# A change to a kernel

A Trainium2 kernel in raw Bass. Each change is traced through the code before it is run; then its result is given, and at the end why.

## The inputs

The reference program's inputs, by name, type and shape:

~~~text
x: float32 [3125, 256]
src: int32 [50000]
dst: int32 [50000]
edge_attr_2: float32 [50000, 2]
edge_type_2: int32 [50000]
L0_gnn_W_forward: float32 [64, 256]
L0_gnn_W_reverse: float32 [64, 256]
L0_gnn_attn_forward: float32 [1, 4, 64]
L0_mix_Wq: float32 [256, 256]
L0_mix_Wkv: float32 [512, 256]
L0_mix_Wproj: float32 [256, 256]
L0_mix_bproj: float32 [256]
L0_ffn_router_w1: float32 [256, 128]
L0_ffn_router_b1: float32 [128]
L0_ffn_router_w2: float32 [128, 6]
L0_ffn_router_b2: float32 [6]
L0_ffn_expert_w1: float32 [6, 256, 256]
L0_ffn_expert_b1: float32 [6, 256]
L0_ffn_expert_w2: float32 [6, 256, 256]
L0_ffn_expert_b2: float32 [6, 256]
L0_ffn_expert_w3: float32 [6, 256, 256]
L0_ffn_expert_b3: float32 [6, 256]
L1_gnn_Wq: float32 [256, 256]
L1_gnn_bq: float32 [256]
L1_gnn_Wk: float32 [256, 256]
L1_gnn_bk: float32 [256]
L1_gnn_Wv: float32 [256, 256]
L1_gnn_bv: float32 [256]
L1_gnn_Wo: float32 [256, 256]
L1_gnn_bo: float32 [256]
L1_mix_W_qkv: float32 [256, 384]
L1_mix_W_out: float32 [128, 256]
L1_mix_b_out: float32 [256]
L1_ffn_attention_mask: float32 [8, 1, 1, 128]
L1_ffn_wr: float32 [256, 1]
L1_ffn_br: float32 [1]
L1_ffn_w1: float32 [256, 1024]
L1_ffn_b1: float32 [1024]
L1_ffn_w2: float32 [1024, 256]
L1_ffn_b2: float32 [256]
L2_gnn_W_rel: float32 [2, 256, 256]
L2_gnn_b_rel: float32 [2, 256]
L2_gnn_W_ih: float32 [1024, 256]
L2_gnn_b_ih: float32 [1024]
L2_gnn_b_hh: float32 [1024]
L2_gnn_W1: float32 [128, 256]
L2_gnn_b1: float32 [128]
L2_gnn_W2: float32 [128, 128]
L2_gnn_b2: float32 [128]
L2_gnn_W3: float32 [256, 128]
L2_gnn_b3: float32 [256]
L2_mix_Wqkv: float32 [256, 768]
L2_mix_Wout: float32 [256, 256]
L2_mix_gamma: float32 [256]
L2_ffn_router_w: float32 [8, 256]
L2_ffn_w1: float32 [8, 256, 256]
L2_ffn_b1: float32 [8, 256]
L2_ffn_w2: float32 [8, 256, 256]
L2_ffn_b2: float32 [8, 256]
L3_gnn_W1: float32 [256, 256]
L3_gnn_a_src1: float32 [4, 64]
L3_gnn_a_dst1: float32 [4, 64]
L3_gnn_b1: float32 [256]
L3_gnn_W2: float32 [256, 256]
L3_gnn_a_src2: float32 [1, 256]
L3_gnn_a_dst2: float32 [1, 256]
L3_gnn_b2: float32 [256]
L3_mix_Wq: float32 [256, 256]
L3_mix_Wk: float32 [256, 256]
L3_mix_Wv: float32 [256, 256]
L3_mix_Wm: float32 [256, 256]
L3_mix_W1: float32 [512, 512]
L3_mix_W2: float32 [512, 256]
L3_mix_g1: float32 [256]
L3_mix_b1: float32 [256]
L3_mix_g2: float32 [256]
L3_mix_b2: float32 [256]
L3_ffn_gate_w: float32 [256, 8]
L3_ffn_gate_b: float32 [8]
L3_ffn_w1: float32 [8, 256, 1024]
L3_ffn_b1: float32 [8, 1024]
L3_ffn_w2: float32 [8, 1024, 256]
L3_ffn_b2: float32 [8, 256]
~~~

## The kernel

This version passes the check below. Parts that the changes do not touch are left out, as marked.

~~~python
from contextlib import ExitStack, contextmanager
import numpy as np
import concourse.bass as bass
from concourse import mybir
F32 = mybir.dt.float32
BF16 = mybir.dt.bfloat16
I32 = mybir.dt.int32
U32 = mybir.dt.uint32
ALU = mybir.AluOpType
ACT = mybir.ActivationFunctionType
X = mybir.AxisListType.X
DVE_ONLY = [mybir.EngineType.DVE]
PE_ONLY = [mybir.EngineType.PE]
ds = bass.ds
P = 128
N = 3125
NT = -(-N // P)
NP = NT * P
# ... lines 19 to 21 left out
CW = 400
NC = NP // CW
# ... lines 24 to 34 left out
class Chain:
    def __init__(self, eng, sem):
        self.eng, self.sem, self.base, self.k = eng, sem, 0, 0
    def __call__(self, ins, meanwhile=None):
        self.k += 1
        ins.then_inc(self.sem, 1)
        if meanwhile:
            meanwhile()
        self.eng.wait_ge(self.sem, self.base + self.k)
    def note(self, ins):
        self.k += 1
        ins.then_inc(self.sem, 1)
    @contextmanager
    def loop(self, count, per):
        start = self.base + self.k
        with self.eng.Fori(0, count) as i:
            self.base, self.k = (i * per + start if per else start), 0
            yield i
            assert self.k == per, f"the turn links {self.k} instructions, not {per}"
        self.base, self.k = start + count * per, 0
class Kit:
    def __init__(self, nc, dram):
        self.nc, self.dram, self.loads = nc, dram, 0
class Stage:
    def __init__(self, kit, name):
        self.kit, self.nc, self.name = kit, kit.nc, name
        self.ctx, self.sems = ExitStack(), []
    def __enter__(self):
        return self
    def sb(self, name, shape, dt=F32):
        return self.ctx.enter_context(self.nc.sbuf_tensor(f"{self.name}_{name}", shape, dt))
    def ps(self, name, shape, dt=F32):
        return self.ctx.enter_context(self.nc.psum_tensor(f"{self.name}_{name}", shape, dt))
    def sem(self, name):
        s = self.nc.alloc_semaphore(f"{self.name}_{name}")
        self.sems.append(s)
        return s
# ... lines 72 to 76 left out
def bcast(ap, n, at):
    shape = list(ap.shape)
    shape.insert(at, n)
    return ap.unsqueeze(at).to_broadcast(shape)
def rank_edges(kit, name, orders, room):
    nc, dram = kit.nc, kit.dram
# ... lines 83 to 106 left out
        after = s.sb("after", [P, NT])
# ... lines 108 to 130 left out
        loaded, blanked, blank_set, dve_chain = (s.sem(n) for n in ("loaded", "blanked", "blank_set", "dve_chain"))
# ... lines 132 to 385 left out
def scatter_slots(pool, order, scattered, placed=None):
# ... lines 387 to 416 left out
        through = s.sb("through", [1, ST])
# ... lines 418 to 422 left out
        loaded, keyed, copied, rowed, turned, walled, stored, chain = (
            s.sem(n) for n in ("loaded", "keyed", "copied", "rowed", "turned", "walled", "stored", "chain"))
# ... lines 425 to 491 left out
def sum_pass(kit, name, order, row_table, acc, guest):
    nc = kit.nc
    F = row_table.shape[1]
    RING = 4
    buckets = order["buckets"]
    with Stage(kit, name) as s:
# ... lines 498 to 502 left out
        loaded, apart, hotted, summed, merged = (s.sem(n) for n in ("loaded", "apart", "hotted", "summed", "merged"))
# ... lines 504 to 508 left out
        with nc.Block() as block:
# ... lines 510 to 526 left out
            def _(pe):
                units = beside.tensor(pe)
# ... lines 529 to 537 left out
            def _(act):
                act.wait_ge(loaded, 32)
                units = beside.scalar(act)
                def hots(n):
                    if n >= RING:
                        act.wait_ge(summed, (n - RING + 1) * SB)
                    for k in range(SB):
                        ins = nc.scalar.activation(hot[:, n % RING, k, :], kit.iota[:], ACT.Abs, scale=-1.0,
                                                   bias=lo[:, n * SB + k:n * SB + k + 1])
                    ins.then_inc(apart, 1)
                    act.wait_ge(apart, n + 1)
                    nc.scalar.activation(hot[:, n % RING], hot[:, n % RING], ACT.Relu, scale=-1.0,
                                         bias=kit.ones[:, 0:1]).then_inc(hotted, 1)
# ... lines 551 to 557 left out
            def _(dve):
                units = beside.vector(dve)
# ... lines 560 to 571 left out
class SoftmaxMix:
    SOFT, KEYS, CONTEXT = NT + 2, 2 * NC + 1, NT + 1
    UNITS = SOFT + KEYS + 1 + CONTEXT + 1 + NC + 1
    def __init__(self, kit, s, xn, wq, wk, wv, wo, q_t, k, scale):
        self.kit, self.nc = kit, kit.nc
        self.xn, self.wq, self.wk, self.wv, self.wo, self.q_t, self.k, self.scale = xn, wq, wk, wv, wo, q_t, k, scale
        self.top, self.total = s.sb("mix_top", [P, 2, 8]), s.sb("mix_total", [P, 2])
        work = s.sb("mix_work", [P, 4 * CW])
        self.shifted, self.e = (work[:, 2 * D * j:2 * D * (j + 1)].rearrange("p (u d) -> p u d", u=2) for j in range(2))
        self.neg, self.inv = s.sb("mix_neg", [P, 2]), s.sb("mix_inv", [P, 2])
        self.kv = work[:, 0:4 * D].rearrange("p (u d) -> p u d", u=2)
        self.a = work[:].rearrange("p (u f n) -> p u f n", u=2, f=2)
        self.ctx = s.sb("mix_ctx", [P, 2, P])
        self.ps_in, self.ps_out = s.ps("mix_ps_in", [P, 2, 512]), s.ps("mix_ps_out", [P, 2, 512])
        self.asked, self.lowered, self.raised, self.divided, self.turned, self.q_kept = (
            s.sem(f"mix_{n}") for n in ("asked", "lowered", "raised", "divided", "turned", "q_kept"))
        self.key_made, self.key_kept, self.topped, self.keys_soft, self.totalled = (
            s.sem(f"mix_{n}") for n in ("key_made", "key_kept", "topped", "keys_soft", "totalled"))
        self.rowed, self.row_kept, self.added, self.scaled, self.chain = (
            s.sem(f"mix_{n}") for n in ("rowed", "row_kept", "added", "scaled", "chain"))
        self.passed, self.passed_kept, self.made, self.out_kept = (
            s.sem(f"mix_{n}") for n in ("passed", "passed_kept", "made", "out_kept"))
    def nodes(self, t):
        return slice(t * P, (t + 1) * P)
    def chunk(self, c):
        return slice(c * CW, (c + 1) * CW)
    def tensor(self, pe):
        nc, kit = self.nc, self.kit
# ... lines 600 to 713 left out
    def vector(self, dve):
        nc, kit = self.nc, self.kit
        link = Chain(dve, self.chain)
# ... lines 717 to 738 left out
        dve.wait_ge(self.key_kept, 2 * NC)
# ... lines 740 to 750 left out
        for h in range(2):
            v.tensor_scalar(self.ctx[:, h, :], self.ctx[:, h, :], self.scale, None, ALU.mult).then_inc(self.scaled, 1)
        dve.sem_inc(self.out_kept, 2)
        yield
        for i in range(NC + 1):
            if i >= 1:
                c = i - 1
                for o in range(2):
                    dve.wait_ge(self.made, 2 * c + (o + 1))
                    v.tensor_copy(self.k[:, o, self.chunk(c)], self.ps_out[:, o, 0:CW]).then_inc(self.out_kept, 1)
            yield
class LinearMix:
    HEADS, GROUP = 8, 2
    ROWS = HEADS * GROUP
    PAD = HEADS * (GROUP - 1)
    TILES, TURNS = NT + 2, NC // GROUP
    UNITS = TILES + 3 + TURNS * (4 * GROUP + 4 + 2 * GROUP)
    def __init__(self, kit, s, xn, weights, floor, plus, shrink, dst, add):
        self.kit, self.nc, self.xn, self.dst = kit, kit.nc, xn, dst
        self.sources = [kit.dram[n] for n in weights]
        self.buffers = [s.sb(f"mix_{n}", list(kit.dram[n].shape)) for n in weights]
        self.wq, self.wk, self.wv, self.wo, self.spread = self.buffers[0:5]
        self.floor, self.plus, self.shrink = floor, plus, shrink
        self.bias = self.buffers[5] if add else None
        power, krow, vrow = (s.sb(f"mix_{n}", [P, 2, w]) for n, w in (("power", CW), ("krow", D), ("vrow", D)))
        self.power, self.krow, self.vrow = power, krow, vrow
        self.inv, self.joint, self.ctx_t = power[0:self.ROWS, 0, :], krow, vrow[:, :, 0:P]
        self.q = s.sb("mix_q", [P, 2, self.GROUP * CW])
        self.den = s.sb("mix_den", [P, 2, self.PAD + self.ROWS])
        self.ps = [s.ps(f"mix_ps{j}", [P, 512]) for j in range(3)]
        self.weights_in, self.asked, self.lowered, self.raised, self.q_done = (
            s.sem(f"mix_{n}") for n in ("weights_in", "asked", "lowered", "raised", "q_done"))
        self.rowed, self.kept, self.v_kept, self.added, self.masked = (
            s.sem(f"mix_{n}") for n in ("rowed", "kept", "v_kept", "added", "masked"))
        self.joined, self.joint_kept, self.counted, self.inverted, self.spreads, self.divided = (
            s.sem(f"mix_{n}") for n in ("joined", "joint_kept", "counted", "inverted", "spreads", "divided"))
        self.made, self.out_done, self.chain = (s.sem(f"mix_{n}") for n in ("made", "out_done", "chain"))
# ... lines 788 to 791 left out
    def sync(self, sp):
        for to, frm in zip(self.buffers, self.sources):
            sp.dma_start(to[:], frm).then_inc(self.weights_in, 16)
        sp.wait_ge(self.weights_in, 16 * len(self.buffers))
    def tensor(self, pe):
        nc, kit, ps, G = self.nc, self.kit, self.ps, self.GROUP
        pe.wait_ge(self.weights_in, 16 * len(self.buffers))
        for i in range(self.TILES):
            if i >= 2:
# ... lines 801 to 804 left out
                for h in range(2):
                    nc.tensor.matmul(ps[2][:, h * P:(h + 1) * P], self.vrow[0:n, t % 2, h * P:(h + 1) * P],
                                     self.krow[0:n, t % 2, h * P:(h + 1) * P], start=t == 0 and h == 0, stop=t == NT - 1,
                                     skip_group_check=True)
# ... lines 809 to 828 left out
        for g in range(self.TURNS):
# ... lines 830 to 845 left out
            if g:
                pe.wait_ge(self.inverted, g)
# ... lines 848 to 855 left out
            for j in range(2 * G):
                c, h = j // 2, j % 2
                pe.wait_ge(self.inverted, g + 1)
# ... lines 859 to 864 left out
            for c in range(G):
# ... lines 866 to 868 left out
                for o in range(2):
# ... lines 870 to 872 left out
                    ins.then_inc(self.made, 1)
                yield
                yield
    def scalar(self, act):
        nc, ps, G = self.nc, self.ps, self.GROUP
        def power(j, u, got, n):
            to = self.power[:, u, 0:n]
            nc.scalar.activation(to, got, ACT.Relu, scale=-1.0).then_inc(self.lowered, 1)
            act.wait_ge(self.lowered, j + 1)
            nc.scalar.activation(to, to, ACT.Exp, scale=-1.0).then_inc(self.raised, 1)
        for i in range(self.TILES):
            if i < NT:
                act.wait_ge(self.rowed, i + 1)
                if i >= 2:
                    act.wait_ge(self.kept, i - 1)
                    act.wait_ge(self.added, i - 1)
                nc.scalar.copy(self.vrow[:, i % 2, :], ps[i % 2][:, D:2 * D]).then_inc(self.v_kept, 1)
                power(i, i % 2, ps[i % 2][:, 0:D], D)
            yield
        yield
        yield
        for h in range(2):
            act.wait_ge(self.joined, h + 1)
            nc.scalar.copy(self.joint[:, h, :], ps[h][:, 0:D]).then_inc(self.joint_kept, 1)
        yield
        for g in range(self.TURNS):
            for j in range(2 * G):
                n = 2 * G * g + j
                act.wait_ge(self.asked, n + 1)
                if j >= 2:
                    act.wait_ge(self.q_done, n - 1)
                power(NT + n, j % 2, ps[j % 2][:, 0:CW], CW)
                yield
            for _ in range(2 * G + 4 + 2 * G):
                yield
    def vector(self, dve):
        nc, kit, ps, G = self.nc, self.kit, self.ps, self.GROUP
        link = Chain(dve, self.chain)
# ... lines 911 to 932 left out
        for g in range(self.TURNS):
# ... lines 934 to 943 left out
            v.reciprocal(self.inv, self.inv).then_inc(self.inverted, 1)
# ... lines 945 to 951 left out
                yield
            yield
            for c in range(G):
                for o in range(2):
                    dve.wait_ge(self.made, done + 2 * c + o + 1)
                    to = self.at(self.dst, o, G * g + c)
                    if self.bias is not None:
                        v.scalar_tensor_tensor(out=to, in0=ps[o][:, 0:CW], scalar=self.bias[:, o:o + 1], in1=to, op0=ALU.add,
                                               op1=ALU.add).then_inc(self.out_done, 1)
                    else:
# ... lines 962 to 967 stand in the diff
    W = V + 1
    F = H * W
    M = F + H
    R = SB * H
    KW = D if kind == "dot" else 0
    keyed = kind != "dual"
    RW = row_table.shape[1]
    RWS = RW if kind == "dual" else KW + M
    LAG = 1 if kind == "dot" else 2
    RING = LAG + 2
# ... lines 978 to 980 left out
    HALF = RW // 2
    act_heads = {"dual": 3, "dot": 0, "add": 2 if H > 1 else 1}[kind]
    buckets = order["buckets"]
# ... lines 984 to 986 left out
    KEYS = RING * H
    with Stage(kit, name) as s:
# ... lines 989 to 1009 left out
        if kind == "dual":
            dirs = s.sb("dirs", [P, 2, ST])
            msg = s.sb("msg", [P, 2, SB, HALF])
# ... lines 1013 to 1027 left out
        loaded, hotted, columns_hot, expanded, used = (
            s.sem(n) for n in ("loaded", "hotted", "columns_hot", "expanded", "used"))
# ... lines 1030 to 1033 left out
        weighed_act, weighed_dve, summed, merged, rescaled, raised, apart, chain = (
            s.sem(n) for n in ("weighed_act", "weighed_dve", "summed", "merged", "rescaled", "raised", "apart", "chain"))
# ... lines 1036 to 1051 left out
        with nc.Block() as block:
            @block.sync
            def _(sp):
                n = 3
                sp.dma_start(index[:], order["other"]).then_inc(loaded, 16)
                sp.dma_start(lo[:], order["lo"]).then_inc(loaded, 16)
                sp.dma_start(last[:], order["last"]).then_inc(loaded, 16)
                if kind == "dual":
                    sp.dma_start(dirs[:], order["dirs"]).then_inc(loaded, 16)
                if beside:
                    beside.sync(sp)
                for n in range(NB):
# ... lines 1064 to 1071 left out
                    for h in range(H):
                        sp.dma_start(wall[h * SB:(h + 1) * SB, b, :],
                                     order["walls"][n * SB:(n + 1) * SB, :]).then_inc(walled[b], 16)
                    sp.dma_start(chain_wall[:, b, 0:H * SEQ],
                                 order["chains"][n:n + 1, 0:H, :].rearrange("n h c -> n (h c)")).then_inc(walled[b], 16)
            @block.gpsimd
            def _(pool):
                pool.wait_ge(loaded, 64 if kind == "dual" else 48)
                for n in range(NB):
                    if n >= RING and kind == "dual":
                        pool.wait_ge(used, n - RING + 1)
                    for k in range(SB):
                        t = n * SB + k
                        if n >= RING and kind != "dual":
                            pool.wait_ge(summed, (n - RING) * SB + k + 1)
# ... lines 1087 to 1090 left out
            def _(dve):
                link = Chain(dve, chain)
                v = nc.vector
                units = beside.vector(dve) if beside else None
# ... lines 1095 to 1143 left out
                def chain_maxima(n, c):
# ... lines 1145 to 1158 left out
                    v.scalar_tensor_tensor(out=fall[:], in0=carried, scalar=chain_wall[:, b, 1:2], in1=top[:, :, 1],
                                           op0=ALU.add, op1=ALU.subtract).then_inc(chained, 1)
# ... lines 1161 to 1167 left out
                def lower(n, c):
# ... lines 1169 to 1171 left out
                    v.tensor_tensor(shifted[:], score, ps_a[:, BACK:BACK + R], ALU.subtract).then_inc(lowered, 1)
                    v.tensor_tensor(values(c)[:, :, F:M], by_head(ps_a[:, BACK:BACK + R]), bcast(last[:, ds(n * SB, SB)], H, 2),
                                    ALU.mult).then_inc(listed, 1)
                def weigh(n, c):
# ... lines 1176 to 1180 left out
                    src = bcast(msg[:, c % 2, :, 0:V], H - act_heads, 2) if kind == "dual" else out
                    v.tensor_tensor(out, src, scale, ALU.mult).then_inc(weighed_dve, 1)
                def rescale(n, c, r):
# ... lines 1184 to 1188 left out
                    v.tensor_tensor(a, a, bcast(ps_c[:, at_:at_ + H], W, 2), ALU.mult).then_inc(rescaled, 1)
                def merge(n, c, r, tiles):
                    for k in tiles:
                        dve.wait_ge(summed, n * SB + (k + 1))
# ... lines 1193 to 1245 left out
            def _(pe):
                units = beside.tensor(pe) if beside else None
# ... lines 1248 to 1359 left out
            def _(act):
                units = beside.scalar(act) if beside else None
                def hots(n, c):
# ... lines 1363 to 1365 left out
                    for k in range(SB):
                        ins = nc.scalar.activation(hot[:, c % RING, k, :], kit.iota[:], ACT.Abs, scale=-1.0,
                                                   bias=lo[:, ds(n * SB + k, 1)])
                    ins.then_inc(apart, 1)
                    act.wait_ge(apart, n + 1)
                    nc.scalar.activation(hot[:, c % RING], hot[:, c % RING], ACT.Relu, scale=-1.0,
                                         bias=kit.ones[:, 0:1]).then_inc(hotted, 1)
# ... lines 1373 to 1390 left out
                def weigh(n, c):
# ... lines 1392 to 1394 left out
                    for k in range(SB):
                        for h in range(act_heads):
                            out = parts(c)[:, k, h, 0:V]
                            src = msg[:, c % 2, k, 0:V] if kind == "dual" else out
# ... lines 1399 to 1422 left out
def layernorm(kit, name, src, dst, gamma=None, beta=None, add_to=None):
# ... lines 1424 to 1426 left out
    with Stage(kit, name) as s:
        square = s.sb("square", [P, 2, 2, CW])
        root = s.sb("root", [NC, CW])
        scaled = s.sb("scaled", [P, 2, CW])
# ... lines 1431 to 1433 left out
        averaged, centred, squared, spread, rooted, inverted, sent, normed, chain = (
            s.sem(n) for n in ("averaged", "centred", "squared", "spread", "rooted", "inverted", "sent", "normed", "chain"))
        def chunk(y, c):
            return y[:, :, c * CW:(c + 1) * CW]
        with nc.Block() as block:
            @block.tensor
            def _(pe):
                def mean(c):
# ... lines 1442 to 1475 left out
            def _(dve):
# ... lines 1477 to 1485 left out
                for c in range(NC):
                    dve.wait_ge(sent, c + 1)
                    by = ps_root[:, c % 4, 0:CW]
# ... lines 1489 to 1498 left out
class Layer:
    def __init__(self, w, src, dst, bias=None, func="linear", add=False, blocks=None, scale=1.0,
                 floor=0.0, plus=0.0, other=None, diagonal=False):
        self.diagonal = diagonal
        self.floor, self.plus, self.other = floor, plus, other
        self.w, self.src, self.dst, self.bias, self.func, self.add = w, src, dst, bias, func, add
        self.ins = sum(x.shape[1] for x in (src if isinstance(src, tuple) else (src,)))
        self.outs = blocks or w.shape[2] // P
        self.scale = scale
        self.dve = isinstance(func, str)
def bank_free(j, n):
    return j + 1 if j >= 4 else j + 4 * ((n - 1 - j) // 4) + 5 - n
def layers(kit, name, stack, loads=(), last=None):
# ... lines 1512 to 1520 left out
        loaded, made_act, taken_act, made_dve, taken_dve, lowered, raised, chain = (
            s.sem(n) for n in ("loaded", "made_act", "taken_act", "made_dve", "taken_dve", "lowered", "raised", "chain"))
# ... lines 1523 to 1626 left out
def turn_rows(kit, name, rows, dst, add=False, bias=None):
# ... lines 1628 to 1681 left out
def rows_of(kit, name, groups, finish, sink=None, setup=None):
# ... lines 1683 to 1685 left out
        ps = [s.ps(f"ps{j}", [P, DEPTH, 512]) for j in range(len(groups))]
        made, taken, chain = (s.sem(n) for n in ("made", "taken", "chain"))
# ... lines 1688 to 1726 left out
def context(kit, name, ksrc, wk, vsrc, wv, halves, out, elu, den=None, col_scale=None, scale=1.0):
# ... lines 1728 to 1738 left out
        made, lowered, raised, taken, summed, chain, ready = (
            s.sem(n) for n in ("made", "lowered", "raised", "taken", "summed", "chain", "ready"))
# ... lines 1741 to 1828 left out
        maxed, raised, chain = s.sem("maxed"), s.sem("raised"), s.sem("chain")
# ... lines 1830 to 1852 left out
        ready, raised, chain = s.sem("ready"), s.sem("raised"), s.sem("chain")
# ... lines 1854 to 1897 left out
def experts(kit, name, xnt, x, weights, biases, last_bias, comb_t, func, to_scatter=None):
    nc = kit.nc
    EX = weights[0].shape[1]
    HB = weights[0].shape[3] // P
# ... lines 1902 to 1904 left out
        hidden = [s.sb(f"hidden{j}", [P, 2, HB, CW]) for j in range(hid)]
# ... lines 1906 to 1909 left out
        made, taken, gate_made, gated, result, added = (
            s.sem(n) for n in ("made", "taken", "gate_made", "gated", "result", "added"))
        scattered = [s.sem(f"scattered{b}") for b in range(4)]
        def chunk(n):
            return slice(n // EX * CW, (n // EX + 1) * CW)
# ... lines 1915 to 1998 left out
        ps = s.ps("ps", [P, 4, 4])
        loaded, made, placed = s.sem("loaded"), s.sem("made"), s.sem("placed")
# ... lines 2001 to 2021 left out
def finish_directed(kit, name, acc, out):
    nc = kit.nc
    H, V = 4, 65
# ... lines 2025 to 2034 left out
        maxed, turned, spread, fallen, raised, chain, all_max = (
            s.sem(n) for n in ("maxed", "turned", "spread", "fallen", "raised", "chain", "all_max"))
# ... lines 2037 to 2068 left out
def finish_softmax(kit, name, acc, heads, width, out, own_score=None, own_dram=None):
    nc = kit.nc
    H, V = heads, width
# ... lines 2072 to 2078 left out
        loaded, fallen, raised, chain = (s.sem(n) for n in ("loaded", "fallen", "raised", "chain"))
# ... lines 2080 to 2127 left out
        loaded, cleared, compared, counted, own, chain = (
            s.sem(n) for n in ("loaded", "cleared", "compared", "counted", "own", "chain"))
# ... lines 2130 to 2181 left out
def gates(kit, name, agg, w, bias, hn):
    nc = kit.nc
    with Stage(kit, name) as s:
# ... lines 2185 to 2187 left out
        ps = s.ps("ps", [P, 6, 512])
        b = s.sb("b", [P, 6])
        made, taken, celled, bent, out_done = (
            s.sem(n) for n in ("made", "taken", "celled", "bent", "out_done"))
        with nc.Block() as block:
# ... lines 2193 to 2202 left out
            def _(act):
                act.sem_inc(taken, 6)
                act.wait_ge(celled, 1)
                with act.Fori(0, NC) as c:
                    for o in range(6):
# ... lines 2208 to 2210 left out
                        nc.scalar.activation(gate[:, o, :], ps[:, o, 0:CW], ACT.Tanh if o in (2, 3) else ACT.Sigmoid,
                                             bias=b[:, o:o + 1]).then_inc(taken, 1)
# ... lines 2213 to 2230 left out
        lowered, raised, divided, chain = (s.sem(n) for n in ("lowered", "raised", "divided", "chain"))
# ... lines 2232 to 2288 left out
        loaded, ready, raised, chosen, counted, chain = (
            s.sem(n) for n in ("loaded", "ready", "raised", "chosen", "counted", "chain"))
# ... lines 2291 to 2344 left out
def move_rows(kit, name, rows, table, place, scatter, blank=None):
# ... lines 2346 to 2374 left out
def run_experts(kit, name, given, result):
    nc, dram = kit.nc, kit.dram
    HB = 8
    R = CAPT * P
    with Stage(kit, name) as s:
        w1 = s.sb("w1", [P, 2, 2, HB * P])
        w2 = s.sb("w2", [P, 2, HB, D])
        b1 = s.sb("b1", [P, 2, HB])
        b2 = s.sb("b2", [1, 2, D])
        got = s.sb("got", [P, 2, CAPT, D])
        got_t = s.sb("got_t", [P, 2, R])
        hidden = s.sb("hidden", [P, HB, R])
# ... lines 2387 to 2390 left out
        loaded = [s.sem(f"loaded{b}") for b in range(2)]
        stored = [s.sem(f"stored{b}") for b in range(2)]
        turned, copied, made, taken, summed, written = (
            s.sem(n) for n in ("turned", "copied", "made", "taken", "summed", "written"))
        with nc.Block() as block:
# ... lines 2396 to 2446 left out
            def _(act):
                act.sem_inc(taken, 4)
                with act.Fori(0, EXPERTS // 2) as i:
                    for b in range(2):
                        e = i * 2 + b
                        act.wait_ge(loaded[b], i * 80 + 80)
                        for o in range(HB):
                            act.wait_ge(made, e * HB + (o + 1))
                            nc.scalar.activation(hidden[:, o, :], ps_h[:, o % 4, 0:R], ACT.Relu,
                                                 bias=b1[:, b, o:o + 1]).then_inc(taken, 1)
# ... lines 2457 to 2481 left out
def constants(kit, ctx):
    nc = kit.nc
    kit.ident = ctx.enter_context(nc.sbuf_tensor("ident", [P, P], F32))
    kit.iota = ctx.enter_context(nc.sbuf_tensor("iota", [P, P], F32))
    kit.earlier = ctx.enter_context(nc.sbuf_tensor("earlier", [P, P], F32))
    kit.later = ctx.enter_context(nc.sbuf_tensor("later", [P, P], F32))
    kit.tile_no = ctx.enter_context(nc.sbuf_tensor("tile_no", [P, ST], F32))
    kit.ones = ctx.enter_context(nc.sbuf_tensor("ones", [P, P], F32))
    kit.mean = ctx.enter_context(nc.sbuf_tensor("mean", [P, P], F32))
    kit.mean_to = ctx.enter_context(nc.sbuf_tensor("mean_to", [P, NC, NC], F32))
    kit.node = ctx.enter_context(nc.sbuf_tensor("node", [P, 1], F32))
    kit.eps = ctx.enter_context(nc.sbuf_tensor("eps", [P, 1], F32))
    kit.heads = ctx.enter_context(nc.sbuf_tensor("heads", [P, P], F32))
    kit.pick = ctx.enter_context(nc.sbuf_tensor("pick", [P, 8, P], F32))
    with Stage(kit, "constants") as s:
        loaded, filled, cleared = s.sem("loaded"), s.sem("filled"), s.sem("cleared")
# ... lines 2498 to 2513 left out
def load(kit, name, pairs):
    nc = kit.nc
    with Stage(kit, name) as s:
        loaded = s.sem("loaded")
        with nc.Block() as block:
            @block.sync
            def _(sp):
                for to, frm in pairs:
                    sp.dma_start(to, frm).then_inc(loaded, 16)
# ... lines 2523 to 2530 left out
def add_in(kit, name, x, other, bias=None):
# ... lines 2532 to 2540 left out
def stretch(kit, name, x, gamma, beta):
    nc = kit.nc
    with Stage(kit, name) as s:
        with nc.Block() as block:
            @block.vector
            def _(dve):
                for f in range(2):
                    nc.vector.tensor_scalar(x[:, f, :], x[:, f, :], gamma[:, f:f + 1], beta[:, f:f + 1], ALU.mult,
                                            ALU.add)
# ... lines 2550 to 2570 left out
class Memory:
    def __init__(self, kit):
        self.kit, self.ctx = kit, ExitStack()
    def __enter__(self):
        return self
    def __call__(self, name, shape, dt=F32):
        return self.ctx.enter_context(self.kit.nc.sbuf_tensor(name, shape, dt))[:]
    def loaded(self, *names):
        d = self.kit.dram
        self.kit.loads += 1
        bufs = [self(f"{n}_sb{self.kit.loads}", list(d[n].shape)) for n in names]
        load(self.kit, f"load{self.kit.loads}", list(zip(bufs, (d[n] for n in names))))
        return bufs
    def spread(self, *names):
        d = self.kit.dram
        self.kit.loads += 1
        bufs = [self(f"{n}_sb{self.kit.loads}", [P, d[n].shape[1]]) for n in names]
        load(self.kit, f"load{self.kit.loads}",
             [(b, d[n].rearrange("o n -> (o n)").partition_broadcast(P)) for b, n in zip(bufs, names)])
        return bufs
    def __exit__(self, *e):
        self.ctx.close()
def node_rows(table, t, first=0):
    return table[ds(t * P + first, P), :]
def layer0(kit, x, xn, order, scratch, later):
    layernorm(kit, "L0_norm", x, xn)
    with Memory(kit) as m:
# ... lines 2598 to 2601 left out
        def sink(sp, t, u, extra, sem=None):
            if sp is not None:
                sp.dma_start(node_rows(scratch["L0"], t), extra["row"][:, u, :]).then_inc(sem, 16)
# ... lines 2605 to 2607 left out
    with Memory(kit) as m:
        acc = m("L0_acc", [P, NT, 264])
# ... lines 2610 to 2636 left out
def layer1(kit, x, xn, order, scratch):
    nc = kit.nc
    layernorm(kit, "L1_norm", x, xn)
    m0 = Memory(kit)
    q = m0("L1_q", [P, NT, D])
    with Memory(kit) as m:
# ... lines 2643 to 2658 left out
        def sink(sp, t, u, extra, sem=None):
            if sp is not None:
                sp.dma_start(node_rows(scratch["L1_kv"], t), extra["kv"][:, u, :]).then_inc(sem, 16)
            return 1
        rows_of(kit, "L1_table", [(xn, wkv, 2 * D), (xn, wq, D)], finish, sink=sink, setup=setup)
    with Memory(kit) as m:
        acc = m("L1_acc", [P, NT, 272])
# ... lines 2666 to 2673 left out
    with Memory(kit) as m:
        wq, wk, wv, wo, bo = m.loaded("L1_mq", "L1_mk", "L1_mv", "L1_mo", "L1_mb")
        q, k, total = m("L1_mix_q", [P, 1, NP]), m("L1_mix_k", [P, 1, NP]), m("L1_total", [P, 1])
        ctx, a = m("L1_ctx", [P, 1, P]), m("L1_a", [P, 1, CW])
# ... lines 2678 to 2682 left out
    with Memory(kit) as m:
# ... lines 2684 to 2689 left out
        w1, w2, b1, b2 = m.loaded("L1_w1", "L1_w2", "L1_b1", "L1_b2")
        experts(kit, "L1_ffn", xn, x, [w1, w2], [b1], b2, comb_t, ACT.Gelu_apprx_tanh)
    add_in(kit, "L1_skip", x, xn)
def layer2(kit, x, xn, order, scratch):
    nc = kit.nc
    layernorm(kit, "L2_norm", x, xn)
    for r in range(2):
        with Memory(kit) as m:
            w, b = m.loaded(f"L2_wr{r}", f"L2_br{r}")
            brow, = m.spread(f"L2_brow{r}")
            h = m(f"L2_h{r}", [P, 2, NP])
# ... lines 2701 to 2704 left out
            def sink(sp, t, u, extra, sem=None):
                if sp is not None:
                    sp.dma_start(node_rows(scratch["L2"], t, r * NP), extra["row"][:, u, :]).then_inc(sem, 16)
                return 1
            layers(kit, f"L2_rel{r}", [Layer(w, xn, h, bias=b, func="relu")])
            rows_of(kit, f"L2_table{r}", [(h, w, D)], finish, sink=sink,
                    setup=lambda s: {"row": s.sb("row", [P, 2, D])})
    with Memory(kit) as m0:
        k, gamma = m0("L2_mix_k", [P, 2, NP]), *m0.loaded("L2_mg")
        with Memory(kit) as m:
            agg = m("L2_agg", [P, 2, NP])
            with Memory(kit) as m2:
                acc = m2("L2_acc", [P, NT, D])
                wq, wk, wv, wo = m2.loaded("L2_mq", "L2_mk", "L2_mv", "L2_mo")
                sum_pass(kit, "L2_edges", order, scratch["L2"], acc,
                         lambda s: SoftmaxMix(kit, s, xn, wq, wk, wv, wo, agg, k, 32.0 ** -0.5))
                turn_rows(kit, "L2_turn", acc, agg)
            wih, bih = m.loaded("L2_wih", "L2_bih")
            hn = m("L2_hn", [P, 2, NP])
            gates(kit, "L2_gates", agg, wih, bih, hn)
            w1, b1, w2, b2, w3, b3 = m.loaded("L2_w1", "L2_b1", "L2_w2", "L2_b2", "L2_w3", "L2_b3")
            h1, h2 = m("L2_head_h1", [P, 1, CW]), m("L2_head_h2", [P, 1, CW])
            layers(kit, "L2_head", [Layer(w1, hn, h1, bias=b1, func="relu"), Layer(w2, h1, h2, bias=b2, func="relu"),
                                    Layer(w3, h2, x, bias=b3, add=True)])
        layernorm(kit, "L2_mix_norm", k, None, gamma=gamma, add_to=x)
    layernorm(kit, "L2_norm2", x, xn)
    with Memory(kit) as m:
        comb_t = m("L2_comb_t", [P, NP])
        with Memory(kit) as m2:
            rw, = m2.loaded("L2_rw")
            route(kit, "L2", m2, xn, rw, None, 8, comb_t, True)
        e1, e2, eb1, eb2 = m.loaded("L2_e1", "L2_e2", "L2_eb1", "L2_eb2")
        experts(kit, "L2_experts", xn, x, [e1, e2], [eb1], eb2, comb_t, ACT.Gelu)
    add_in(kit, "L2_skip", x, xn)
def attend(kit, name, j, heads, src, order, table, acc, guest=None):
    nc = kit.nc
    V = D // heads + 1
    F = heads * V
    with Memory(kit) as m:
# ... lines 2744 to 2749 stand in the diff
                row = s.sb("row", [P, 2, F + heads])
                return {"row": row, "prod": s.sb("prod", [P, 2, D]), "ones": [row[:]]}
            def finish(dve, link, t, u, banks, extra):
                row, prod = extra["row"][:, u, :], extra["prod"]
                nc.vector.tensor_copy(row[:, 0:F].rearrange("p (h v) -> p h v", h=heads)[:, :, 0:V - 1],
                                      banks[0][:, 0:D].rearrange("p (h v) -> p h v", h=heads))
                nc.vector.tensor_tensor(prod[:, 0, :], banks[0][:, 0:D], a_src, ALU.mult)
                link(nc.vector.tensor_tensor(prod[:, 1, :], banks[0][:, 0:D], a_dst, ALU.mult))
                both = prod[:].rearrange("p a (h v) -> p (a h) v", h=heads)
                nc.vector.tensor_reduce(row[:, F:F + heads], both[:, 0:heads], X, ALU.add)
                nc.vector.tensor_reduce(s_src[:, ds(t, 1), :].squeeze(1), both[:, 0:heads], X, ALU.add)
                return nc.vector.tensor_reduce(s_dst[:, ds(t, 1), :].squeeze(1), both[:, heads:2 * heads], X, ALU.add)
            def sink(sp, t, u, extra, sem=None):
                if sp is not None:
                    sp.dma_start(node_rows(table, t), extra["row"][:, u, :]).then_inc(sem, 16)
                return 1
            rows_of(kit, f"{name}_table", [(src, w, D)], finish, sink=sink, setup=setup)
            own_scores(kit, f"{name}_own_scores", s_src, s_dst, own)
            split = s_parts.rearrange("p t (h three) -> p t h three", three=3)
            three_parts(kit, f"{name}_parts", s_dst, [split[:, :, :, j] for j in range(3)])
        acc = acc[:, :, 0:F + heads]
        edge_pass(kit, f"{name}_edges", "add", order, table, s_parts, heads, V - 1, acc, guest)
        finish_softmax(kit, f"{name}_finish", acc, heads, V, acc[:, :, 0:D], own_score=own, own_dram=table)
def three_parts(kit, name, value, parts):
    nc = kit.nc
    with Stage(kit, name) as s:
        left = s.sb("left", list(value.shape))
        chain = s.sem("chain")
        with nc.Block() as block:
            @block.vector
            def _(dve):
                link = Chain(dve, chain)
                v = nc.vector
                link(v.tensor_copy(parts[0], value))
                link(v.tensor_tensor(left[:], value, parts[0], ALU.subtract))
                link(v.tensor_copy(parts[1], left[:]))
                link(v.tensor_tensor(left[:], left[:], parts[1], ALU.subtract))
                link(v.tensor_copy(parts[2], left[:]))
def own_scores(kit, name, a, b, out):
    nc = kit.nc
    with Stage(kit, name) as s:
        chain = s.sem("chain")
        with nc.Block() as block:
            @block.vector
            def _(dve):
                link = Chain(dve, chain)
                link(nc.vector.tensor_tensor(out, a, b, ALU.add))
                nc.vector.scalar_tensor_tensor(out=out, in0=out, scalar=0.2, in1=out, op0=ALU.mult, op1=ALU.max)
def layer3(kit, x, xn, order, scratch):
    nc = kit.nc
    layernorm(kit, "L3_norm", x, xn)
    m0 = Memory(kit)
    msg = m0("L3_msg", [P, 2, NP])
# ... lines 2803 to 2826 stand in the diff
        with Memory(kit) as m2:
            place = m2("L3_place", [P, NT], U32)
            gw, = m2.loaded("L3_gw")
            gb, = m2.spread("L3_gateb")
            logits, rows = m2("L3_logits", [P, NT, EXPERTS]), m2("L3_given", [P, NT, D])
            def finish(dve, link, t, u, banks, extra):
                nc.vector.tensor_tensor(logits[:, t, :], banks[0][:, 0:EXPERTS], gb, ALU.add)
                return nc.vector.tensor_copy(rows[:, t, :], banks[1][:, 0:D])
            rows_of(kit, "L3_logit_rows", [(xn, gw, EXPERTS), (xn, None, D)], finish)
            assign(kit, "L3_assign", logits, place, back, scale)
            move_rows(kit, "L3_give", rows, scratch["given"], place, True)
        run_experts(kit, "L3_experts", scratch["given"], scratch["made"])
        rows = m("L3_taken", [P, NT, D])
        move_rows(kit, "L3_take", rows, scratch["made"], back, False)
# ... lines 2841 to 2846 left out
SCRATCH = {
# ... lines 2848 to 2850 left out
    "L0": ((NP, 136), F32), "L1_kv": ((NP, 520), F32), "L2": ((2 * NP, D), F32),
    "L3a": ((NP, 264), F32), "L3b": ((NP, 258), F32),
    "given": ((2 * EXPERTS * CAPT * P, D), F32), "made": ((EXPERTS * CAPT * P, D), F32),
}
def program(nc, dram, out):
    kit = Kit(nc, dram)
    scratch = {n: nc.dram_tensor(f"scratch_{n}", shape, dt).ap() for n, (shape, dt) in SCRATCH.items()}
    with ExitStack() as ctx:
        constants(kit, ctx)
        x = ctx.enter_context(nc.sbuf_tensor("x", [P, 2, NP], F32))[:]
        by_dst = ctx.enter_context(nc.sbuf_tensor("bucket_by_dst", [1, ST], I32))[:]
        by_src = ctx.enter_context(nc.sbuf_tensor("bucket_by_src", [1, ST], I32))[:]
# ... lines 2863 to 2865 left out
        xn = ctx.enter_context(nc.sbuf_tensor("xn", [P, 2, NP], F32))[:]
        with ExitStack() as until_scattered:
            record, dest = (until_scattered.enter_context(nc.sbuf_tensor(n, shape, dt))[:] for n, shape, dt in
                            (("src_record", [P, ET, 4], I32), ("src_dest", [P, ET], U32)))
            later = {"key": dram["src"], "given": dram["dst0"], "table": scratch["by_src"], "buckets": by_src,
# ... lines 2871 to 3008 left out
def kernel(**inputs):
# ... lines 3010 to 3013 left out
    dram = {k[3:]: nc.dram_tensor(k, v.shape, mybir.dt.from_np(v.dtype), kind="ExternalInput").ap()
# ... lines 3015 to 3019 left out
~~~

## The check

Each version is built for the chip and then run in the instruction-level simulator with its race detector on. The run must end, and the outputs must be finite and agree with the reference within bounds. A version can fail by a data race, a semaphore race, a deadlock, NaN or inf, wrong values, a read of memory that it has not written, or a refusal by the build. The simulator fills memory that was never written with NaN and refuses most reads of bytes that still belong to an earlier tile. The race detector takes semaphore waits and drains, with what follows from them, as order. Queue order serves between TensorE's matmuls and transposes, except in the row-tile case below; on another engine it does not order a compute instruction's write after an earlier compute instruction's read, whatever the distance. It also counts as data races, when nothing orders them, two engines on one PSUM bank and 32-partition quadrant, reads included; two matmuls from different row tiles of one tiling mode into one bank and quadrant; and two Pool instructions in which different Q7 cores both read or both write the same 16 partitions, the cores being counted from each operand's start partition. A wait on an engine's compute instruction covers its earlier compute instructions. Most reads of SBUF or PSUM bytes last written under another tensor's name are refused, padding included.

## Change 1, to the kernel above

~~~diff
--- before.py
+++ after.py
@@ -962,6 +962,188 @@
                         v.tensor_copy(to, ps[o][:, 0:CW]).then_inc(self.out_done, 1)
                 yield
                 yield
+class MessageMlp:
+    NORM = NC + 4 + 1 + NC
+    DENSE = 6 * NC + 2
+    UNITS = 2 * NORM + DENSE
+    def __init__(self, kit, s, xn, msg, x):
+        self.kit, self.nc, self.xn, self.msg, self.x = kit, kit.nc, xn, msg, x
+        names = ("L3_m1", "L3_m2", "L3_g1c", "L3_b1c", "L3_g2c")
+        self.sources = [kit.dram[n] for n in names]
+        self.buffers = [s.sb(f"mlp_{n}", list(kit.dram[n].shape)) for n in names]
+        self.w1, self.w2, self.g1, self.b1, self.g2 = self.buffers
+        self.h = s.sb("mlp_h", [P, 2, 4, CW])
+        self.square = self.h[:, 0].rearrange("p (u f) n -> p u f n", u=2)
+        self.root, self.scaled = self.h[0:NC, 1, 0, :], self.h[:, 1, 2:4, :]
+        self.shift = s.sb("mlp_shift", [P, 4])
+        self.ps = [s.ps(f"mlp_ps{j}", [P, 512]) for j in range(3)]
+        self.weights_in, self.shifts, self.shift_kept, self.w_scaled, self.chain = (
+            s.sem(f"mlp_{n}") for n in ("weights_in", "shifts", "shift_kept", "w_scaled", "chain"))
+        self.averaged, self.centred, self.squared, self.summed, self.rooted, self.inverted, self.sent, self.normed = (
+            s.sem(f"mlp_{n}") for n in ("averaged", "centred", "squared", "summed", "rooted", "inverted", "sent", "normed"))
+        self.hidden_made, self.hidden_kept, self.out_made, self.out_kept = (
+            s.sem(f"mlp_{n}") for n in ("hidden_made", "hidden_kept", "out_made", "out_kept"))
+    def chunk(self, y, c):
+        return y[:, :, c * CW:(c + 1) * CW]
+    def dense(self):
+        for c in range(NC + 1):
+            for o in (0, 1):
+                yield ("hidden", c, o) if c < NC else None
+            if c:
+                for o in (0, 1):
+                    yield ("out", c - 1, o)
+            if c < NC:
+                for o in (2, 3):
+                    yield ("hidden", c, o)
+    def sync(self, sp):
+        for to, frm in zip(self.buffers, self.sources):
+            sp.dma_start(to[:], frm).then_inc(self.weights_in, 16)
+        sp.wait_ge(self.weights_in, 16 * len(self.buffers))
+    def bank(self, k):
+        return self.ps[k % 3][:, 0:CW]
+    def wait_bank(self, eng, units, k):
+        if k < 3 or units[k - 3] is None:
+            return
+        what, c, o = units[k - 3]
+        if what == "hidden":
+            eng.wait_ge(self.hidden_kept, 4 * c + o + 1)
+        else:
+            eng.wait_ge(self.out_kept, 2 * c + o + 1)
+    def tensor(self, pe):
+        nc, kit, ps = self.nc, self.kit, self.ps
+        pe.wait_ge(self.weights_in, 16 * len(self.buffers))
+        for o in range(4):
+            for f in range(2):
+                ins = nc.tensor.matmul(ps[2][:, o:o + 1], self.w1[:, 2 + f, o * P:(o + 1) * P], self.b1[:, f:f + 1],
+                                       start=o == 0 and f == 0, stop=f == 1, skip_group_check=True)
+        ins.then_inc(self.shifts, 1)
+        def norm(n):
+            for i in range(NC + 4):
+                if i >= 4:
+                    c = i - 4
+                    pe.wait_ge(self.squared, n * NC + c + 1)
+                    if c == 0:
+                        pe.wait_ge(self.shift_kept, 1)
+                        if n:
+                            pe.wait_ge(self.out_kept, 2 * NC)
+                    for f in range(2):
+                        ins = nc.tensor.matmul(ps[2][0:NC, 0:CW], kit.mean_to[:, c, :], self.square[:, c % 2, f, :],
+                                               start=c == 0 and f == 0, stop=c == NC - 1 and f == 1)
+                    ins.then_inc(self.summed, 1)
+                if i < NC:
+                    if i >= 2:
+                        pe.wait_ge(self.centred, n * NC + i - 1)
+                    elif n:
+                        pe.wait_ge(self.hidden_kept, 4 * NC)
+                        pe.wait_ge(self.out_kept, 2 * NC - 1)
+                    for f in range(2):
+                        ins = nc.tensor.matmul(ps[i % 2][:, 0:CW], kit.mean[:], self.chunk(self.msg, i)[:, f], start=f == 0,
+                                               stop=f == 1)
+                    ins.then_inc(self.averaged, 1)
+                yield
+            yield
+            for c in range(NC):
+                pe.wait_ge(self.inverted, n + 1)
+                pe.wait_ge(self.centred, n * NC + NC)
+                if c >= 2:
+                    pe.wait_ge(self.normed, n * NC + c - 1)
+                nc.tensor.matmul(ps[c % 2][:, 0:CW], kit.pick[0:NC, c, :], self.root, start=True, stop=True
+                                 ).then_inc(self.sent, 1)
+                yield
+        yield from norm(0)
+        units = list(self.dense())
+        for k, unit in enumerate(units):
+            if unit is not None:
+                what, c, o = unit
+                self.wait_bank(pe, units, k)
+                if what == "hidden":
+                    pe.wait_ge(self.w_scaled, 1)
+                    pe.wait_ge(self.normed, c + 1 if k >= 3 else NC - 1 + (k >= 1))
+                    src = [self.chunk(self.xn, c)[:, f] for f in range(2)] + [self.chunk(self.msg, c)[:, f] for f in range(2)]
+                    w, made = self.w1, self.hidden_made
+                else:
+                    pe.wait_ge(self.hidden_kept, 4 * c + 4)
+                    src = [self.h[:, c % 2, f, :] for f in range(4)]
+                    w, made = self.w2, self.out_made
+                for f, r in enumerate(src):
+                    ins = nc.tensor.matmul(self.bank(k), w[:, f, o * P:(o + 1) * P], r, start=f == 0, stop=f == 3)
+                ins.then_inc(made, 1)
+            yield
+        yield from norm(1)
+    def scalar(self, act):
+        nc, kit, ps = self.nc, self.kit, self.ps
+        act.wait_ge(self.shifts, 1)
+        nc.scalar.copy(self.shift[:], ps[2][:, 0:4]).then_inc(self.shift_kept, 1)
+        def norm(n):
+            for i in range(NC + 4):
+                if 2 <= i < NC + 2:
+                    c = i - 2
+                    act.wait_ge(self.centred, n * NC + c + 1)
+                    if c >= 2:
+                        act.wait_ge(self.summed, n * NC + c - 1)
+                    nc.scalar.activation(self.square[:, c % 2], self.chunk(self.msg, c), ACT.Square).then_inc(self.squared, 1)
+                if i == NC + 3:
+                    act.wait_ge(self.summed, n * NC + NC)
+                    nc.scalar.activation(self.root, ps[2][0:NC, 0:CW], ACT.Sqrt, bias=kit.eps[0:NC, :]).then_inc(self.rooted, 1)
+                yield
+            for _ in range(1 + NC):
+                yield
+        yield from norm(0)
+        for k, unit in enumerate(self.dense()):
+            if unit is not None and unit[0] == "hidden":
+                c, o = unit[1:]
+                act.wait_ge(self.hidden_made, 4 * c + o + 1)
+                nc.scalar.activation(self.h[:, c % 2, o, :], self.bank(k), ACT.Relu, bias=self.shift[:, o:o + 1]
+                                     ).then_inc(self.hidden_kept, 1)
+            yield
+        yield from norm(1)
+    def vector(self, dve):
+        nc, kit, ps = self.nc, self.kit, self.ps
+        link = Chain(dve, self.chain)
+        v = nc.vector
+        dve.wait_ge(self.weights_in, 16 * len(self.buffers))
+        dve.wait_ge(self.shifts, 1)
+        for f in range(2):
+            ins = v.tensor_scalar(self.w1[:, 2 + f, :], self.w1[:, 2 + f, :], self.g1[:, f:f + 1], None, ALU.mult)
+        ins.then_inc(self.w_scaled, 1)
+        def norm(n):
+            for i in range(NC + 4):
+                if i < NC:
+                    to = self.chunk(self.msg, i)
+                    dve.wait_ge(self.averaged, n * NC + i + 1)
+                    if n:
+                        dve.wait_ge(self.out_kept, 2 * i + 2)
+                    v.tensor_tensor(to, to, bcast(ps[i % 2][:, 0:CW], 2, 1), ALU.subtract).then_inc(self.centred, 1)
+                if i == NC + 3:
+                    dve.wait_ge(self.rooted, n + 1)
+                    v.reciprocal(self.root, self.root).then_inc(self.inverted, 1)
+                yield
+            yield
+            for c in range(NC):
+                dve.wait_ge(self.sent, n * NC + c + 1)
+                dve.wait_ge(self.squared, n * NC + NC)
+                dve.wait_ge(self.centred, n * NC + NC)
+                by, to = bcast(ps[c % 2][:, 0:CW], 2, 1), self.chunk(self.msg, c)
+                if n == 0:
+                    v.tensor_tensor(to, to, by, ALU.mult).then_inc(self.normed, 1)
+                else:
+                    ins = v.tensor_tensor(self.scaled, to, by, ALU.mult).then_inc(self.normed, 1)
+                    dve.wait_ge(self.normed, NC + c + 1)
+                    for f in range(2):
+                        x = self.chunk(self.x, c)[:, f]
+                        ins = v.scalar_tensor_tensor(out=x, in0=self.scaled[:, f, :], scalar=self.g2[:, f:f + 1], in1=x,
+                                                     op0=ALU.mult, op1=ALU.add)
+                    link(ins)
+                yield
+        yield from norm(0)
+        for k, unit in enumerate(self.dense()):
+            if unit is not None and unit[0] == "out":
+                c, o = unit[1:]
+                dve.wait_ge(self.out_made, 2 * c + o + 1)
+                dve.wait_ge(self.normed, NC)
+                v.tensor_copy(self.chunk(self.msg, c)[:, o], self.bank(k)).then_inc(self.out_kept, 1)
+            yield
+        yield from norm(1)
 def edge_pass(kit, name, kind, order, row_table, key_rows, heads, width, acc, guest=None):
     nc = kit.nc
     H, V = heads, width
@@ -2744,6 +2926,7 @@
         own, s_dst = m(f"{name}_own", [P, NT, heads]), m(f"{name}_sdst", [P, NT, heads])
         s_parts = m(f"{name}_sparts", [P, NT, 3 * heads], BF16)
         with Memory(kit) as m2:
+            src = src(m2)
             w, a_src, a_dst = m2.loaded(f"L3_g{j}", f"L3_as{j}", f"L3_ad{j}")
             s_src = m2(f"{name}_ssrc", [P, NT, heads])
             def setup(s):
@@ -2803,24 +2986,19 @@
     with Memory(kit) as m:
         acc, gb1, gb2 = m("L3_acc", [P, NT, 264]), *m.loaded("L3_gb1", "L3_gb2")
         rows = acc[:, :, 0:D]
-        attend(kit, "L3a", 1, 4, xn, order, scratch["L3a"], acc,
+        attend(kit, "L3a", 1, 4, lambda m2: xn, order, scratch["L3a"], acc,
                lambda s: LinearMix(kit, s, xn, ("L3_mq", "L3_mk", "L3_mv", "L3_mm", "spread"), -3e38, 1e-6, float(N), msg, False))
-        with Memory(kit) as m2:
+        def between(m2):
             h = m2("L3_h", [P, 2, NP])
             turn_rows(kit, "L3_h_turn", rows, h, bias=gb1)
             elu_in_place(kit, "L3_elu", h)
-            attend(kit, "L3b", 2, 1, h, order, scratch["L3b"], acc)
+            return h
+        attend(kit, "L3b", 2, 1, between, order, scratch["L3b"], acc, lambda s: MessageMlp(kit, s, xn, msg, x))
         turn_rows(kit, "L3_add", rows, x, add=True, bias=gb2)
+    m0.ctx.close()
     with Memory(kit) as m:
-        w1, w2, g1, b1, g2, b2 = m.loaded("L3_m1", "L3_m2", "L3_g1c", "L3_b1c", "L3_g2c", "L3_b2c")
-        layernorm(kit, "L3_msg_norm", msg, msg)
-        stretch(kit, "L3_msg_stretch", msg, g1, b1)
-        h = m("L3_mh", [P, 4, CW])
-        out = m("L3_mout", [P, 2, NP])
-        layers(kit, "L3_mix_mlp", [Layer(w1, (xn, msg), h, func="relu"), Layer(w2, h, out)])
-        layernorm(kit, "L3_out_norm", out, None, gamma=g2, add_to=x)
+        b2, = m.loaded("L3_b2c")
         add_in(kit, "L3_mix_skip", x, xn, bias=b2)
-    m0.ctx.close()
     layernorm(kit, "L3_norm2", x, xn)
     with Memory(kit) as m:
         back, scale = m("L3_back", [P, NT], U32), m("L3_scale", [P, NT])
~~~

### Trace

1. Hunks in order.
 - Hunk 1 adds `MessageMlp`: five weight buffers, `mlp_h` [P,2,4,400], `mlp_shift`, three PSUM banks `mlp_ps0..2`, 17 semaphores, and views `square` (h[:,0]), `root` (h[0:8,1,0]) and `scaled` (h[:,1,2:4]).
 - Hunk 2 makes `src` in `attend` a call on `m2`.
 - Hunk 3 passes `lambda m2: xn` for L3a and `between` for L3b, gives L3b the guest, drops the later layernorm/stretch/layers sequence, and moves `m0.ctx.close()` ahead of the bias-only `add_in`.

2. Constants. N=3125 gives NT=25, NP=3200, NC=8. `NORM` = 8+4+1+8 = 21, and `norm` yields 12+1+8 = 21 on PE, ACT and DVE. `dense()` yields 4 for c=0, 6 for each of c=1..7 and 4 for c=8, which is 50 = `6 * NC + 2`. Unit counts agree.

3. Is the algebra kept? The old code stretched msg by g1, b1. Here `w1[:, 2+f]` is scaled by g1, after PE computes the shift from the unscaled w1 (`dve.wait_ge(self.shifts, 1)`), and hidden units wait `w_scaled`. The shift enters as the Relu bias. Slots 2 and 3 of `src` are msg, matching `(xn, msg)`. The second norm multiplies by g2 and adds to x; b2 still comes from `add_in`. The values are equivalent.

4. Lifetimes. `between` allocates `L3_h` in `m2`, which closes before `edge_pass`. msg lives in `m0`, closed after L3b's guest ends. The guest's buffers are DMA-written under their own names, with `weights_in` at 80 awaited on PE and DVE. `shift` is written by ACT and later read by ACT; between them ACT passes waits such as `hidden_made`, behind PE's `shift_kept` wait. All of these are written before use.

5. norm(0), first trips. PE i=0,1 fill banks 0,1 with no earlier user; i=2 waits `centred` ≥ 1 before bank 0 again. ACT squares chunk c at i=c+2 and waits `summed` c-1 for its half of `square`. PE c=0 at i=4 waits `shift_kept`, so bank 2's shift columns are out. At i=11 the sum reaches 8, Sqrt follows, and DVE inverts. `sent` c=0 waits `centred` 8 and c=2 waits `normed` 1. DVE waits `squared` 8 before rewriting msg. No gap and no cycle.

6. norm(0) into dense. k=0 (bank 0) waits `normed` 7, covering sent c=6. k=1 (bank 1) waits 8, covering sent c=7. k=2 uses bank 2, whose Sqrt read lies behind `inverted`. The author needs these counts because `wait_bank` returns for k<3; here they fit.

7. Dense, middle. c=1 is k=4..9: hidden(1,0), hidden(1,1), out(0,0), out(0,1), hidden(1,2), hidden(1,3). k=6, bank 0, follows units[3] = hidden(0,3), `hidden_kept` 4. k=9, bank 0, follows units[6] = out(0,0), `out_kept` 1. `h[c%2]` reuse: ACT's hidden(2,0) waits `hidden_made` 9, which PE issues after out(0,*), so those reads are covered.

8. Dense, last trip. c=7 is k=40..45: hidden, hidden, out(6,0)=42, out(6,1)=43, hidden(7,2)=44, hidden(7,3)=45. c=8: None at 46 and 47, out(7,0)=48, out(7,1)=49. Banks: 43→1, 44→2, 45→0, 48→0, 49→1. k=48 checks units[45], `hidden_kept` 32: right. k=49 checks units[46], which is None, so `wait_bank` returns. Yet bank 1's last user is k=43, read by DVE's copy that raises `out_kept` to 14. PE's last guest wait on that semaphore is 13, at k=45. `hidden_kept` comes from ACT, which in the guest's dense part waits only on `hidden_made`, so the guest's own waits show nothing about copy 14. By the guest's own waits this is a first unordered pair: matmul k=49 against the DVE read of out(6,1), both on bank 1.

9. Does dense-to-norm(1) close correctly? For n=1, i=0 and i=1 both run `pe.wait_ge(self.hidden_kept, 4 * NC)` and `pe.wait_ge(self.out_kept, 2 * NC - 1)`, that is 32 and 15. i=0 writes bank 0, last used by out(7,0), whose copy is number 15: closed. i=1 writes `ps[1]`, last used by k=49, out(7,1), whose DVE copy is number 16. Fifteen does not cover it. `2 * NC` is awaited only at i=4, for bank 2, which no late output uses. i=1 waits on no `centred`, so the guest gives no edge from copy 16 to this matmul.

10. The counts 32, 15 and 16 fit banks 0, 1 and 2 if the two None slots did not consume a bank index: out(7,0) would be 46 (bank 1) and out(7,1) 47 (bank 2). With the Nones counted by `enumerate`, the outputs move to banks 0 and 1 and the waits miss one of them. The fault is therefore in the guest's own bookkeeping.

11. Could the host supply the order? PE runs host matmuls between units, waiting on DVE results, and such a wait would cover earlier DVE copies. The copy is guest unit 49 and the matmul unit 51; the older pair is 43 against 49. How many units run per batch and which DVE results PE awaits there lie in left-out lines, so the printed code does not prove the order. The Trainium skill's PSUM page says TensorE writing while VectorE reads the same bank and quadrant raises an error with no hardware arbitration, so the pair needs an edge.

12. The rest of norm(1). DVE's subtract at i waits `out_kept` 2i+2. PE i=2 waits `centred` 9, behind all copies. ACT's square over h[:,0] follows `centred` 9, thus `averaged` 9, thus PE's out reads. `root` follows `summed` 16; `scaled` follows `sent`, behind out(7,*). Its reuse is covered by `link(ins)`, and its read by `normed` NC+c+1. These close.

13. Operand rules. The subtract and multiply each have one PSUM input; matmul outputs are 400 fp32, inside one bank; no Pool or DMA instruction touches PSUM. Legal.

14. Weighing. Everything checks except bank 1 at the dense tail: k=49 with no wait, and norm(1) i=1 waiting 15 where 16 is needed. The second, only two units apart, is the more likely to be flagged. Only unseen host waits could hide both. The forecast is a PSUM bank data race between PE and DVE, with a pass the alternative if the host's batch waits happen to cover it.

Verdict before the run: it fails with a data race (chance of passing: 36 in 100).

### Result

The version failed with a data race.

~~~text
PsumBankConflict: PSUM bank conflict (core 0): PE WRITE(L3b_edges_mlp_ps1) and the earlier DVE READ(L3b_edges_mlp_ps1) both use PSUM bank 6, partitions 0-31, and nothing orders them: the earlier instruction is DVE instruction #9255 and engine PE is only synchronized with DVE instructions through #9254.
Prior Instruction I-80389 : DVE TensorCopy wait:S[L3b_edges_mlp_normed]>=8 out=[dt.float32@L3_msg_set+6000:[[6400, 128], [1, 400]]] in=[dt.float32@L3b_edges_mlp_ps1_set:[[512, 128], [1, 400]]]  update:S[L3b_edges_mlp_out_kept]++1
Current Instruction I-87174 :  PE Matmult wait:S[L3b_edges_mlp_out_kept]>=15 out=[dt.float32@L3b_edges_mlp_ps1_set:[[512, 128], [1, 400]]] in=[dt.float32@L3_msg_set+400:[[6400, 128], [1, 400]], dt.float32@mean_set:[[128, 128], [1, 128]]] start_tensor_calc=True stop_tensor_calc=False tile_size=(128, 128) tile_position=(0, 0) 
~~~

## Trying a fix

Step 9: the PE write is `norm(1)` at `i=1`, waiting `out_kept` >= 15; DVE #9255 is copy 16, out(7,1), in `ps1`. The `i=1` wait must be 16. Step 8's `None` return in `wait_bank` is the same slip; the search must go back to the bank's real last user.

~~~diff
--- before.py
+++ after.py
@@ -1003,7 +1003,10 @@
         return self.ps[k % 3][:, 0:CW]
     def wait_bank(self, eng, units, k):
-        if k < 3 or units[k - 3] is None:
+        k -= 3
+        while k >= 0 and units[k] is None:
+            k -= 3
+        if k < 0:
             return
-        what, c, o = units[k - 3]
+        what, c, o = units[k]
         if what == "hidden":
             eng.wait_ge(self.hidden_kept, 4 * c + o + 1)
@@ -1036,5 +1039,5 @@
                     elif n:
                         pe.wait_ge(self.hidden_kept, 4 * NC)
-                        pe.wait_ge(self.out_kept, 2 * NC - 1)
+                        pe.wait_ge(self.out_kept, 2 * NC - 1 + i)
                     for f in range(2):
                         ins = nc.tensor.matmul(ps[i % 2][:, 0:CW], kit.mean[:], self.chunk(self.msg, i)[:, f], start=f == 0,
~~~

At `i=0` PE still waits for copy 15; at `i=1` it waits for 16, so bank 1 is free. Unit 49 now waits for copy 14, the read of unit 43. Copy 16 lies two units before its waiter, the lag that `centred` already uses, so a deadlock is unlikely. Bank 2 is covered by `hidden_kept` 32 and `out_kept` 16. What remains is a hidden fault later in `norm(1)` or in the stages after it. Chance of passing: 88 in 100.

The patched version passed the check.

The pass confirms the patched version under the check; it was not run on a chip. The patch cures the reported fault by giving `ps1` its last reader's count and leaves `i=0` at 15. The `wait_bank` hunk supplies the guest's own wait for copy 14. No run tested it alone, so its need is not proven, and it may repeat order from left-out host lines. No part of the change is given up, and no further place to mend shows.

## Why change 1 failed

The deciding rule comes from the check and the Trainium skill's PSUM page: two engines on one PSUM bank and quadrant need an order, reads included. Before the change `L3b` had no guest; the norms and the dense layers were separate calls after it. A chip is exposed too: by that page, where the two accesses meet in time, the hardware does not arbitrate, raises `PSUM_COLLISION`, and colliding reads mostly return wrong data (not run on a chip).

The trace in hindsight. Steps 8 to 10 carried the case, and step 9 named the pair that was flagged. Step 10's origin, counts written as if the `None` slots took no bank, is inference.

Step 1's "the bias-only `add_in`" is false: the call passes `xn` as well as `bias=b2`. Step 13's "matmul outputs are 400 fp32" does not hold for the shift matmuls, which write one column each (`ps[2][:, o:o + 1]`); they too stay inside one bank, so its conclusion stands.

Step 11 rested on left-out host lines; the result shows that they gave no order for units 49 and 51.

Step 8's pair, units 43 and 49, recounts correctly from the guest's waits. The failing run named the later pair instead, although unit 49 stands earlier in PE's program, so a host wait in left-out lines likely orders it. The patched version waits for that copy itself, so its pass does not settle the point.

To carry over. When a guest rotates PSUM banks by an enumerated unit number, count the empty slots, find the last reader of each bank at the hand-over to the next phase, and check that every first write there is ordered after that reader, by a wait for its own semaphore count or by any other wait that covers it.
